# A change to a kernel

A Trainium2 kernel in Tile. Each change is traced through the code before it is run; then its result is given, and at the end why.

## The kernel

This version passes the check below. Parts that the changes do not touch are left out, as marked.

~~~python
import heapq
from contextlib import ExitStack
import concourse.bass as bass
import concourse.tile as tile
from concourse import mybir
from concourse.masks import make_identity
from concourse._compat import with_exitstack
F32 = mybir.dt.float32
F32R = mybir.dt.float32r
BF16 = mybir.dt.bfloat16
FP8 = mybir.dt.float8e4
AF = mybir.ActivationFunctionType
ALU = mybir.AluOpType
AX = mybir.AxisListType
PSUM = bass.MemoryType.PSUM
DRAM = bass.MemoryType.DRAM
P = 128
L = 256
H = 512
DI = 1024
NS = 16
NDT = DI // P
NH = 16
HD = 16
F = 2048
G = 2
NEG = 1000000.0
DSC = 0.25
MAGIC = 12582912.0
LN_EPS = 1e-5
Q_EPS = 1e-5
KROWS = 64
R0 = 2
RM = R0 + 3 * HD
UB = 4
BANKS = {"lg": 1, "mm": 1, "sc": 3}
VW = HD + 1
NB4 = 4
DB = P // NB4
HB = 6
PTB = 2
QKB = 4
WB = 2
DRB = 4
NSL = 32
PREP = -23.0
WSTAT, WQ0, WQ1 = -21.0, 2.0, 2.0
SOFT = -9.3
GATE = (21.4, 23.2, 27.6, 31.4)
OUTP = (25.2, 34.2)
ATT = 41.0
GLEAD = 4.0
WLEAD = (15.0, 7.0)
SLAG = 6
NORM = 82.5
FFN = 91.0
@with_exitstack
def decoder_kernel(ctx, tc, x, xT, ctx_in, mask, winT, wdtT, wbcT, wdpT, woutT, dvec, wqkvT, bqk, bv, wguT, wdnT, out):
    nc = tc.nc
    NB = x.shape[0]
    cp = ctx.enter_context(tc.tile_pool(name="const", bufs=1))
    mp = ctx.enter_context(tc.tile_pool(name="mamba", bufs=1))
    ap_ = ctx.enter_context(tc.tile_pool(name="attn", bufs=1))
    ps = ctx.enter_context(tc.tile_pool(name="ps", bufs=1, space=PSUM))
    dr = ctx.enter_context(tc.tile_pool(name="dram", bufs=1, space=DRAM))
    uid = [0]
    def nm(s):
        uid[0] += 1
        return f"{s}_{uid[0]}"
    def after(later, earlier, sync=False):
        k = mybir.DependencyClass.Sync if sync else mybir.DependencyClass.NoSync
        tc.add_manual_dep(later.ins, earlier.ins.name, mybir.DependencyInfo(k, mybir.DependencyReason.DATA), reason="order")
    def const(shape, dt, s):
        return cp.tile(shape, dt, tag=s, name=s)
    def mt(tag, shape, bufs, dt=F32):
        return mp.tile(shape, dt, tag=tag, name=nm(tag), bufs=bufs)
    def at(tag, shape, bufs, dt=F32):
        return ap_.tile(shape, dt, tag=tag, name=nm(tag), bufs=bufs)
    def qf(shape, dt=F32):
        return ap_.tile(shape, dt, tag="qf", name=nm("qf"), bufs=2)
    heap = []
    now = [0.0]
    def at_time(t, f):
        uid[0] += 1
        heapq.heappush(heap, (t, uid[0], f))
    def defer(dt, f):
        at_time(now[0] + dt, f)
    def wload(src, tag="wr", bufs=3, dt=F32):
        w = mp.tile(list(src.shape), dt, tag=tag, name=nm(tag), bufs=bufs)
        nc.sync.dma_start(out=w, in_=src)
        return w
    def mm_ps(shape, t):
        return ps.tile(shape, F32, tag=t, name=nm(t), bufs=BANKS[t])
    free = {t: [-1e9] * n for t, n in BANKS.items()}
    def chain(t, stages, tag=None, dur=0.0, n=1):
        def go():
            if tag:
                f = free[tag]
                wait = max(f[:n])
                if wait > now[0] + 1e-6:
                    at_time(wait, go)
                    return
                free[tag] = f[n:] + [now[0] + dur] * n
            for dt, fn in stages:
                if dt:
                    defer(dt, fn)
                else:
                    fn()
        at_time(t, go)
    ident = const([P, P], F32, "ident")
# ... lines 111 to 127 left out
    A = const([P, NDT, NB4, NS // NB4], F32, "A")
    for g in range(NB4):
        rep = mt("s", [P, DB, NB4], 3)
        nc.vector.tensor_copy(rep, ident[:, DB * g : DB * g + DB].unsqueeze(2).broadcast_to([P, DB, NB4]))
        p = mm_ps([P, NDT, NB4, NS // NB4], "lg")
        nc.tensor.matmul(
            p.rearrange("p t n j -> p (t n j)"), rep.rearrange("p d n -> p (d n)"), al.rearrange("p t s -> p (t s)"), start=True, stop=True
        )
        nc.vector.tensor_scalar(A[:, :, g, :], p[:, :, 0, :], place[:, 0:1], -1.0, ALU.mult, ALU.mult)
        for n in range(1, NB4):
            t = mt("tmp", [P, NDT, NS // NB4], 2)
            nc.vector.tensor_scalar(t, p[:, :, n, :], place[:, n : n + 1], -1.0, ALU.mult, ALU.mult)
            nc.vector.tensor_tensor(A[:, :, g, :], A[:, :, g, :], t, ALU.add)
    dA_t = []
    for i in range(2):
        t = ps.tile([P, 2, L], F32, tag=f"dA{i}", name=f"dA{i}", bufs=1)
        nc.vector.memset(t[:, :, 0:1], 0.0)
        dA_t.append(t)
    dA_i = [0]
    av_t = ps.tile([P, 2, L], F32, tag="av", name="av", bufs=1)
    avl = [None]
    vaug_f = const([P, 4, NH * VW + 16], F32, "vaug")
    nc.gpsimd.memset(vaug_f, 1.0)
    vaug = vaug_f[:, :, : NH * VW].rearrange("p s (h v) -> p s h v", v=VW)
    sqk_t = [dr.tile([2, NH, KROWS, H], F32, tag=f"sqk{i}", name=f"sqk{i}") for i in range(2)]
    mrow_q = dr.tile([6, NB, H], F32, tag="mrow_q", name="mrow_q")
    mrow_k = dr.tile([6, NB, H], F32, tag="mrow_k", name="mrow_k")
    wdt_t = const([P, NDT, P], F32, "wdt")
    wbc_t = const([P, NDT, 2 * NS], F32, "wbc")
    wqkv_t = const([P, 2, 768], F32, "wqkv")
    def setup_weights():
        nc.sync.dma_start(out=wdt_t, in_=wdtT)
        nc.sync.dma_start(out=wbc_t, in_=wbcT)
    bqk_t = const([P, 2, 2], F32, "bqk")
    bv_t = const([P, 256], F32, "bvt")
    def setup_mask():
        nc.sync.dma_start(out=wqkv_t, in_=wqkvT)
        nc.sync.dma_start(out=bqk_t, in_=bqk)
        nc.sync.dma_start(out=bv_t, in_=bv.broadcast_to([P, 256]))
        msk = qf([NB, 2, H])[:, 0, :]
        nc.sync.dma_start(out=msk, in_=mask.rearrange("b o t -> (b o) t"))
        g = qf([NB, 2, H])[:, 0, :]
        nc.vector.tensor_scalar(g, msk, -1.0, NEG / DSC, ALU.add, ALU.mult)
        for src, rq, rk in ((msk, (0, 1, 2), None), (g, (3, 4, 5), (0, 2, 1))):
            hi = mt("tmp", [NB, H], 2, F32R)
            nc.scalar.copy(hi, src)
            lo = mt("tmp", [NB, H], 2, F32R)
            nc.vector.tensor_tensor(lo, src, hi.bitcast(F32), ALU.subtract)
            for r, t in zip(rq, (hi, hi, lo)):
                nc.sync.dma_start(out=mrow_q[r], in_=t.bitcast(F32))
            if rk is not None:
                for r, t in zip(rk, (hi, hi, lo)):
                    nc.sync.dma_start(out=mrow_k[r], in_=t.bitcast(F32))
        o = at("pT", [KROWS, G, H], PTB)[:, 0, :]
        nc.vector.memset(o, 1.0)
        z = at("pT", [KROWS, G, H], PTB)[:, 0, :]
        nc.vector.memset(z, 0.0)
        for r, t in ((3, o), (4, z), (5, o)):
            nc.sync.dma_start(out=mrow_k[r], in_=t[0:NB, :])
        for i in range(2):
            for k, f_ in ((0, z), (1, o)):
                for r0, r1 in ((0, 2), (RM + 6, KROWS)):
                    n = r1 - r0
                    nc.sync.dma_start(
                        out=sqk_t[i][k, :, r0:r1, :].rearrange("h r t -> r h t"),
                        in_=f_[r0:r1, None, :].broadcast_to([n, NH, H]),
                    )
    gu_q = dr.tile([4, P, 2, 4 * 512], FP8, tag="gu_q", name="gu_q")
    dn_q = dr.tile([2, P, 2, 4 * 512], FP8, tag="dn_q", name="dn_q")
    wsc = const([P, 2], F32, "wsc")
    wiv = const([P, 2], F32, "wiv")
    wst = const([P, 24], F32, "wst")
    def w_load(j):
        c, r = divmod(j, 2)
        src = wguT[:, 2 * r : 2 * r + 2, c * 512 : (c + 1) * 512] if c < 8 else wdnT[:, (c - 8) * 4 + 2 * r : (c - 8) * 4 + 2 * r + 2, :]
        w = at("hq", [P, 2, 512], 4)
        nc.sync.dma_start(out=w, in_=src)
        return w
    def setup_w():
        W = {}
        def load(j):
            W[j] = w_load(j)
        def stat(j):
            nc.vector.tensor_reduce(wst[:, j : j + 1], W.pop(j), AX.XY, ALU.add, apply_absolute_value=True)
        def total():
            s2 = at("ws2", [P, 2], 1)
            nc.vector.tensor_reduce(s2[:, 0:1], wst[:, 0:16], AX.X, ALU.add)
            nc.vector.tensor_reduce(s2[:, 1:2], wst[:, 16:24], AX.X, ALU.add)
            pt = mm_ps([P, 512], "mm")
            ones = at("hq", [P, P], 4)
            nc.vector.memset(ones, 1.0)
            nc.tensor.matmul(pt[:, 0:2], ones, s2, start=True, stop=True)
            nc.vector.tensor_scalar(wsc[:, 0:1], pt[:, 0:1], 1.0 / (2 * F * H), Q_EPS, ALU.mult, ALU.max)
            nc.vector.tensor_scalar(wsc[:, 1:2], pt[:, 1:2], 1.0 / (F * H), Q_EPS, ALU.mult, ALU.max)
            nc.vector.reciprocal(wiv, wsc)
        def clip(j):
            w = W[j]
            k = 0 if j < 16 else 1
            nc.vector.tensor_scalar(w, w, wiv[:, k : k + 1], 1.0, ALU.mult, ALU.min)
            nc.vector.tensor_scalar(w, w, -1.0, MAGIC, ALU.max, ALU.add)
        def quant(j):
            c, r = divmod(j, 2)
            q = mt("fw", [P, 2, 512], 2, FP8)
            nc.scalar.activation(q, W.pop(j), AF.Identity, bias=nmag, saturate=False)
            dst = gu_q[c % 4][:, c // 4] if c < 8 else dn_q[(c - 8) // 2][:, c % 2]
            nc.sync.dma_start(out=dst[:, r * 1024 : (r + 1) * 1024], in_=q.rearrange("p a b -> p (a b)"))
        for j in range(24):
            t = WSTAT + 0.7 * j
            at_time(t - 1.3, lambda j=j: load(j))
            at_time(t, lambda j=j: stat(j))
            t = WQ0 + WQ1 * j
            at_time(t - 1.2, lambda j=j: load(j))
            at_time(t, lambda j=j: clip(j))
            at_time(t + 0.35, lambda j=j: quant(j))
        chain(WSTAT + 0.7 * 24 + 0.2, [(0, total)], "mm", 0.3)
    def layernorm(r, o, t):
        st = at("lst", [P, 2, 6], 2)
        mv = at("lmv", [P, 2, 2], 2)
        rs = at("lrs", [P, 2], 2)
        nb = at("lnb", [P, 2], 2)
        def stats(i):
            nc.vector.bn_stats(st[:, i, :], r[:, i, :])
            nc.vector.bn_aggr(mv[:, i, :], st[:, i, :])
        def small():
            nc.gpsimd.tensor_scalar(rs, mv[:, :, 1], LN_EPS, None, ALU.add)
            nc.gpsimd.tensor_tensor(rs, rs, mhalf, ALU.pow)
            nc.gpsimd.tensor_tensor(nb, mv[:, :, 0], rs, ALU.mult)
            nc.gpsimd.tensor_scalar(nb, nb, -1.0, None, ALU.mult)
        def scale(i):
            nc.scalar.activation(o[:, i, :], r[:, i, :], AF.Identity, bias=nb[:, i : i + 1], scale=rs[:, i : i + 1])
        for i in range(2):
            at_time(t + 0.2 * i, lambda i=i: stats(i))
            at_time(t + 1.0 + 0.2 * i, lambda i=i: scale(i))
        at_time(t + 0.5, small)
    S = [{} for _ in range(NB)]
    def xload(b):
        t = mt("xT", [P, 4, L], 2)
        nc.sync.dma_start(out=t, in_=xT[b].rearrange("(k p) l -> p k l", p=P))
        return t
    win_q, win_t, win_i = [], {}, [0]
    def win_next():
        if win_i[0] < len(win_q):
            _, c0, key = win_q[win_i[0]]
            win_t[key] = wload(winT[:, :, c0 : c0 + 2 * P], "win", WB)
            win_i[0] += 1
    def win_use(ps_t, xt, key):
        project(ps_t, xt, win_t.pop(key))
        defer(0.1, win_next)
    def project(ps_t, xt, ws):
        for i in range(2):
            for k in range(4):
                nc.tensor.matmul(ps_t[:, i, :], ws[:, k, i * P : (i + 1) * P], xt[:, k, :], start=k == 0, stop=k == 3)
    def prep(b):
        st = S[b]
        st["u"] = [None, None]
        T = b * NSL
        def load():
            st["xT"] = xload(b)
        def inproj(d0, t):
            V = {}
            win_q.append((t, d0 * P, (b, d0)))
            def mult():
                V["hs"] = mm_ps([P, 2, L], "lg")
                win_use(V["hs"], st["xT"], (b, d0))
            def first(i):
                if i == 0:
                    V["z"] = mt("tmp", [P, 2, L], 2)
                d = d0 + i
                nc.scalar.activation(V["z"][:, i, :], V["hs"][:, i, :], AF.Identity, bias=cw[:, d, 4:5], scale=cw[:, d, 3:4])
            def conv(i, j):
                z, hs, d, s = V["z"], V["hs"], d0 + i, 3 - j
                nc.vector.scalar_tensor_tensor(
                    z[:, i, s:], hs[:, i, : L - s], cw[:, d, j : j + 1], z[:, i, s:], ALU.mult, ALU.add
                )
            def tanh():
                nc.scalar.activation(V["hs"], V["z"], AF.Tanh)
            def silu():
                if d0 % 4 == 0:
                    st["u"][d0 // 4] = mt("u", [P, 4, L], UB)
                u = st["u"][d0 // 4][:, d0 % 4 : d0 % 4 + 2, :]
                nc.vector.scalar_tensor_tensor(u, V["hs"], 1.0, V["z"], ALU.add, ALU.mult)
            sg = [(0, mult), (1.75, tanh), (2.15, silu)]
            for i in range(2):
                sg.append((0.35 + 0.3 * i, lambda i=i: first(i)))
                for j in (2, 1, 0):
                    sg.append((0.7 + 0.5 * i + 0.15 * (2 - j), lambda i=i, j=j: conv(i, j)))
            chain(t, sg, "lg", 2.3)
        def dt_load():
            st["wdp"] = wload(wdpT, "wr", 1)
        def time_step():
            p = mm_ps([P, 512], "mm")
            for d in range(NDT):
                nc.tensor.matmul(p[:, :L], wdt_t[:, d, :], st["u"][d // 4][:, d % 4, :], start=d == 0, stop=d == NDT - 1)
            def store():
                st["ts"] = mt("ts", [P, L], 1)
                nc.scalar.copy(st["ts"], p[:, :L])
            defer(0.4, store)
        def bc():
            p2 = mm_ps([P, 512], "mm")
            for d in range(NDT):
                nc.tensor.matmul(p2[:32, :L], wbc_t[:, d, :], st["u"][d // 4][:, d % 4, :], start=d == 0, stop=d == NDT - 1)
            def store():
                bc = mt("bc", [32, L], 1)
                nc.scalar.copy(bc, p2[:32, :L])
                st["bcd"] = dr.tile([2 * NS, L], F32, tag="bcd", name=nm("bcd"), bufs=2)
                nc.scalar.dma_start(out=st["bcd"], in_=bc)
            defer(0.4, store)
        def bcast(k, o):
            t = mt(k, [P, NS // NB4, L], 2)
            src = st["bcd"][o : o + NS, :].rearrange("(n j) l -> n (j l)", n=NB4)
            nc.sync.dma_start(out=t, in_=src[None].broadcast_to([DB, NB4, NS // NB4 * L]))
            st[k] = t
        def softplus(hf, t):
            V = {}
            ds = (4 * hf, 4 * hf + 2)
            def mult(d):
                V["p", d] = mm_ps([P, 2, L], "mm")
                for i in range(2):
                    nc.tensor.matmul(V["p", d][:, i, :], st["wdp"][:, (d + i) * P : (d + i + 1) * P], st["ts"], start=True, stop=True)
            def bias(d):
                sp = mt("s", [P, 2, 2, L], 3)
                V["sp", d] = sp
                V["X", d], V["e", d] = sp[:, :, 0, :], sp[:, :, 1, :]
                for i in range(2):
                    nc.scalar.activation(V["X", d][:, i, :], V["p", d][:, i, :], AF.Identity, bias=dv[:, d + i, 6:7])
            def absv(d):
                nc.scalar.activation(V["e", d], V["X", d], AF.Abs)
                nc.scalar.activation(V["e", d], V["e", d], AF.Exp, scale=-1.0)
            def ln():
                V["ln"] = mt("s", [P, 2, 2, L], 3)
                for i, d in enumerate(ds):
                    nc.scalar.activation(V["ln"][:, i], V["e", d], AF.Ln, bias=1.0)
            def one(d):
                V["t"] = mm_ps([P, 2, L], "lg")
                nc.scalar.activation(V["t"], V["e", d], AF.Identity, bias=1.0)
            def rest(d):
                t, X, e = V["t"], V["X", d], V["e", d]
                nc.vector.scalar_tensor_tensor(t, t, 1.0, e, ALU.subtract, ALU.subtract)
                nc.vector.scalar_tensor_tensor(t, X, 0.0, t, ALU.max, ALU.subtract)
            def sums(d):
                t, e = V["t"], V["e", d]
                nc.vector.tensor_tensor(t, t, V["ln"][:, d // 2 % 2], ALU.add)
                nc.vector.tensor_tensor(e, t, st["u"][d // 4][:, d % 4 : d % 4 + 2, :], ALU.mult)
            def store(d):
                nc.scalar.copy(V["X", d], V["t"])
                if d == 0:
                    st["dtd"] = dr.tile([NDT, P, 2, L], F32, tag="dtd", name=nm("dtd"), bufs=3)
                q = st["dtd"][d : d + 2].rearrange("d p k l -> p d (k l)")
                nc.scalar.dma_start(out=q, in_=V["sp", d].rearrange("p d k l -> p d (k l)"))
            def two(d):
                sg = [(0, one), (0.25, rest), (0.6, sums), (0.9, store)]
                chain(now[0], [(dt, lambda f=f: f(d)) for dt, f in sg], "lg", 1.0)
            def lns():
                ln()
                for i, d in enumerate(ds):
                    at_time(now[0] + 0.3 + 1.1 * i, lambda d=d: two(d))
            def one_by_one(i):
                d = ds[i]
                sg = [(0, lambda: mult(d)), (0.45, lambda: bias(d)), (1.0, lambda: absv(d))]
                if i == 0:
                    sg.append((0.6, lambda: one_by_one(1)))
                else:
                    sg.append((1.5, lns))
                chain(now[0], sg, "mm", 0.6)
            at_time(t, lambda: one_by_one(0))
        at_time(T + PREP - 3, load)
        for d in range(0, NDT, 2):
            inproj(d, T + PREP + 3.25 * d / 2)
        t = PREP + 3.25 * 3 + 2.6
        chain(T + t, [(0, time_step)], "mm", 0.5)
        chain(T + t + 0.5, [(0, bc), (1.2, lambda: bcast("B", 0)), (2.0, lambda: bcast("C", NS))], "mm", 0.5)
        at_time(T + t + 0.5, dt_load)
        softplus(0, T + SOFT)
        softplus(1, T + SOFT + 9)
    def scan(b):
        st = S[b]
        H_ = {}
        def fetch(k):
            d, g = divmod(k, NB4)
            t = mt("dtr", [P, 2, L], DRB)
            src = st["dtd"][d, DB * g : DB * g + DB].rearrange("c k l -> c (k l)")
            nc.sync.dma_start(out=t, in_=src.unsqueeze(1).broadcast_to([DB, NB4, 2 * L]))
            st[("dtr", k)] = t
        def first(k):
            H_[k] = mt("h", [P, NS // NB4, L], HB)
            nc.gpsimd.tensor_tensor(H_[k], st["B"], st[("dtr", k)][:, None, 1].broadcast_to([P, NS // NB4, L]), ALU.mult)
        def decay(k, h2):
            d, g = divmod(k, NB4)
            for i in range(2):
                j = 2 * h2 + i
                nc.scalar.activation(dA_t[h2][:, i, 1:], st[("dtr", k)][:, 0, 1:], AF.Exp, scale=A[:, d, g, j : j + 1])
        def run(k, h2):
            seg = H_[k][:, 2 * h2 : 2 * h2 + 2, :].rearrange("p n l -> p (n l)")
            nc.vector.tensor_tensor_scan(seg, dA_t[h2].rearrange("p n l -> p (n l)"), seg, 0.0, ALU.mult, ALU.add)
        def weigh(k):
            st["hC"] = nc.gpsimd.tensor_tensor(H_[k], H_[k], st["C"], ALU.mult)
        def sums(d):
            st["red"] = red = mm_ps([P, 512], "mm")
            for j in range(NS // NB4):
                for g in range(NB4):
                    m = nc.tensor.matmul(
                        red[DB * g : DB * g + DB, :L], sel, H_[4 * d + g][:, j, :], start=j == 0, stop=j == NS // NB4 - 1, tile_position=(0, DB * g)
                    )
                    if j == 0 and g < NB4 - 1:
                        after(m, st["hC"], True)
        def skip(d):
            u = st["u"][d // 4][:, d % 4, :]
            nc.vector.scalar_tensor_tensor(u, u, dv[:, d, 5:6], st["red"][:, :L], ALU.mult, ALU.add)
        for k in range(NSL):
            t = b * NSL + k
            at_time(t - 3.85, lambda k=k: fetch(k))
            at_time(t - 0.75, lambda k=k: first(k))
            for h2 in range(2):
                at_time(t - 0.6 + 0.5 * h2, lambda k=k, h2=h2: decay(k, h2))
                at_time(t + 0.5 * h2, lambda k=k, h2=h2: run(k, h2))
            at_time(t + 0.8, lambda k=k: weigh(k))
            if k % NB4 == NB4 - 1:
                chain(t + 1.25, [(0, lambda k=k: sums(k // NB4)), (0.5, lambda k=k: skip(k // NB4))], "mm", 0.6)
    def attn(b):
        st = S[b]
        sqk = sqk_t[b % 2]
        T = b * NSL
        def load():
            st["ctx"] = wload(ctx_in[b].rearrange("(k p) t -> p k t", p=P), "wr", 1)
            st["ms"] = at("ms", [P, 4], 2)
            nc.sync.dma_start(out=st["ms"], in_=mask[b, 0].rearrange("(k p) -> p k", p=P))
            st["mb"] = at("mb", [P, H], 1)
            nc.sync.dma_start(out=st["mb"], in_=mask[b].broadcast_to([P, H]))
            st["so"] = dr.tile([NH, 2, 32, L], F32, tag="so", name=nm("so"), bufs=2)
            st["sr"] = dr.tile([NH, H], F32, tag="sr", name=nm("sr"), bufs=2)
        def mask_rows():
            for k, src in ((0, mrow_q), (1, mrow_k)):
                nc.sync.dma_start(
                    out=sqk[k, :, RM : RM + 6, :],
                    in_=src[:, b, :][None].broadcast_to([NH, 6, H]),
                )
        def qkproj(m, side, t):
            V = {}
            def mult():
                V["p"] = mm_ps([P, 512], "mm")
                for k in range(2):
                    src = st["x1"] if side == 0 else st["ctx"]
                    nc.tensor.matmul(V["p"], wqkv_t[:, k, 256 * side + m * P : 256 * side + (m + 1) * P], src[:, k, :], start=k == 0, stop=k == 1)
            def bias():
                p = V["p"]
                nc.vector.scalar_tensor_tensor(p, p, bqk_t[:, m, side : side + 1], st["mb"], ALU.add, ALU.mult)
            def hi():
                V["t"] = qf([P, 2, H], F32R)
                nc.scalar.copy(V["t"][:, 0, :], V["p"])
            def lo():
                nc.vector.tensor_tensor(V["t"][:, 1, :], V["p"], V["t"][:, 0, :].bitcast(F32), ALU.subtract)
            def store(s0, n):
                dst = sqk[side, m * 8 : m * 8 + 8, R0:RM, :].rearrange("h (d s) t -> h d s t", s=3)[:, :, s0 : s0 + n, :]
                nc.sync.dma_start(out=dst.rearrange("h d s t -> h d (s t)"), in_=V["t"][:, 0:n, :].rearrange("p s t -> p (s t)").bitcast(F32))
            sg = [(0, mult), (0.3, bias), (0.5, hi), (0.7, lo)]
            for s0, n in ((0, 2), (2, 1)) if side == 0 else ((1, 2), (0, 1)):
                sg.append((1.0, lambda s0=s0, n=n: store(s0, n)))
            chain(t, sg, "mm", 0.85)
        def vproj(s, t):
            V = {}
            def mult():
                V["p"] = mm_ps([P, 256], "mm")
                for k in range(2):
                    nc.tensor.matmul(V["p"], st["ctx"][:, k, s * P : (s + 1) * P], wqkv_t[:, k, 512:768], start=k == 0, stop=k == 1)
            def add():
                nc.vector.tensor_tensor(
                    vaug[:, s, :, 0:HD], V["p"].rearrange("p (h d) -> p h d", h=NH), bv_t.rearrange("p (h d) -> p h d", h=NH), ALU.add
                )
            def scale():
                v = vaug[:, s, :, 0:HD]
                nc.scalar.mul(v, v, st["ms"][:, s : s + 1])
            chain(t, [(0, mult), (0.3, add), (0.55, scale)], "mm", 0.4)
        def gated(d0, t):
            V = {}
            def load():
                st["xTg"] = xload(b)
            def mult():
                V["g"] = mm_ps([P, 2, L], "lg")
                win_use(V["g"], st["xTg"], (b, DI + d0))
            def tanh():
                V["t"] = mt("tmp", [P, 2, L], 2)
                nc.scalar.activation(V["t"], V["g"], AF.Tanh, scale=0.5)
            def silu():
                nc.vector.scalar_tensor_tensor(V["g"], V["t"], 1.0, V["g"], ALU.add, ALU.mult)
            def gate():
                u = st["u"][d0 // 4][:, d0 % 4 : d0 % 4 + 2, :]
                nc.vector.scalar_tensor_tensor(u, u, 0.5, V["g"], ALU.mult, ALU.mult)
            win_q.append((t, DI + d0 * P, (b, DI + d0)))
            if d0 == 0:
                at_time(t - GLEAD, load)
            w = 1.2 if d0 < 6 else 2.5
            chain(t, [(0, mult), (0.65, tanh), (1.0, silu), (w, gate)], "lg", w + 0.15)
        def outproj_load():
            xn = at("xres", [P, 2, H], 3)
            nc.sync.dma_start(out=xn, in_=x[b].rearrange("(k p) h -> p k h", p=P))
            st["x1"] = xn
        def wout_load(hf):
            st[("wout", hf)] = wload(woutT[:, 4 * hf : 4 * hf + 4, :], "wout", 1)
        def outproj(hf, lt, t):
            V = {}
            def mult():
                V["p"] = mm_ps([P, 512], "mm")
                for i in range(4):
                    nc.tensor.matmul(V["p"], st["u"][hf][:, i, lt * P : (lt + 1) * P], st[("wout", hf)][:, i, :], start=i == 0, stop=i == 3)
            def add():
                nc.vector.tensor_tensor(st["x1"][:, lt, :], V["p"], st["x1"][:, lt, :], ALU.add)
            chain(t, [(0, mult), (0.45, add)], "mm", 0.6)
        def fetch(g):
            t = ap_.tile([P, 2, H], F32, tag="qk", name=nm("qk"), bufs=QKB)
            nc.sync.dma_start(out=t, in_=sqk[:, 2 * g : 2 * g + 2].rearrange("s h r t -> (h r) s t"))
            st[("QS", g)] = (t[:, 0, :], t[:, 1, :])
            st[("mx", g)] = at("mx", [P, G, 4], 3)
        def score(lhs, rhs, j, c):
            rows = slice(KROWS * j, KROWS * (j + 1))
            p = mm_ps([P, 512], "sc")
            nc.tensor.matmul(
                p, lhs[rows, c * P : (c + 1) * P].bitcast(F32R), rhs[rows, :].bitcast(F32R), start=True, stop=True
            )
            return p
        def maxima(g, t):
            V = {}
            def split():
                V["d"] = dr.tile([2 * G, 4, P], F32, tag="mxd", name=nm("mxd"), bufs=3)
                mx = st[("mx", g)]
                V["l"] = ml = at("ml", [P, G, 2, 4], 2, F32R)
                nc.gpsimd.tensor_scalar(ml[:, :, 0, :], mx, -1.0, None, ALU.mult)
                nc.gpsimd.tensor_tensor(mx, mx, ml[:, :, 0, :].bitcast(F32), ALU.add)
                nc.gpsimd.tensor_scalar(ml[:, :, 1, :], mx, -1.0, None, ALU.mult)
            def flip():
                V["p"] = mm_ps([P, 512], "mm")
                nc.tensor.transpose(V["p"][: G * 8, :P], V["l"].rearrange("p a b c -> p (a b c)").bitcast(F32), ident)
            def store():
                m = at("mhl", [G * 8, P], 2)
                nc.scalar.copy(m, V["p"][: G * 8, :P])
                nc.scalar.dma_start(out=V["d"].rearrange("r c p -> (r c) p"), in_=m)
            def load():
                nc.sync.dma_start(out=st[("QS", g)][0][KROWS - 2 : KROWS + 2, :], in_=V["d"].rearrange("r c p -> r (c p)"))
            at_time(t, split)
            chain(t + 0.25, [(0, flip), (0.25, store), (0.9, load)], "mm", 0.4)
        def first_pass(g, c, t):
            V = {}
            def mult():
                QS, KS = st[("QS", g)]
                V["p"] = [score(QS, KS, j, c) for j in range(G)]
            def top():
                for j in range(G):
                    nc.vector.tensor_reduce(st[("mx", g)][:, j, c : c + 1], V["p"][j], AX.X, ALU.max)
            chain(t, [(0, mult), (0.22, top)], "sc", 0.4, 2)
        def second_pass(g, c, t):
            V = {}
            def mult():
                QS, KS = st[("QS", g)]
                V["p"] = [score(KS, QS, j, c) for j in range(G)]
            def exp():
                V["e"] = at("pT", [P, G, H], PTB)
                for j in range(G):
                    V["x"] = nc.scalar.activation(V["e"][:, j, :], V["p"][j], AF.Exp, scale=DSC)
            def values():
                av = av_t[:, g % 2, :]
                for j in range(G):
                    for t in range(2):
                        k = 2 * j + t
                        c0 = (G * g + j) * VW
                        m = nc.tensor.matmul(
                            av[32 * k : 32 * k + 32, :],
                            vaug_f[:, c, c0 : c0 + 32],
                            V["e"][:, j, t * L : (t + 1) * L],
                            start=c == 0,
                            stop=c == 3,
                            tile_position=(0, 32 * k),
                        )
                        if j < G - 1:
                            after(m, V["x"], True)
            def store():
                o = at("o", [P, L], 2)
                nc.scalar.copy(o, av_t[:, g % 2, :])
                dst = st["so"][G * g : G * g + G].rearrange("h t r l -> (h t r) l")
                nc.scalar.dma_start(out=dst, in_=o)
            sg = [(0, mult), (0.15, exp), (0.6, values)]
            if c == 3:
                sg.append((0.9, store))
            chain(t + 0.5, sg, "sc", 0.4, 2)
# ... lines 610 to 621 left out
        def norm_scale():
            rc = at("rc", [P, 64], 1)
            nc.vector.reciprocal(rc, st["sm"])
            nc.gpsimd.tensor_tensor(rc, rc, st["mr"], ALU.mult)
            defer(0.3, lambda: nc.sync.dma_start(out=st["sr"].rearrange("h (a e) -> (h a) e", a=8), in_=rc))
        def norm_load():
            for m in range(2):
                nc.sync.dma_start(out=st["no"][m][:, 1, :], in_=st["sr"][8 * m : 8 * m + 8, :][:, None, :].broadcast_to([8, HD, H]))
        def norm(m):
            x1 = st["x1"]
            oc, rb = (st["no"][m][:, k, :] for k in range(2))
            nc.gpsimd.tensor_tensor(oc, oc, rb, ALU.mult)
            nc.gpsimd.tensor_tensor(x1[:, m, :], oc, x1[:, m, :], ALU.add)
        def norm_end():
            layernorm(st["x1"], st["x1"], now[0])
            st["x2"] = st["x1"]
        for i in range(4):
            gated(2 * i, T + GATE[i])
        for hf in range(2):
            at_time(T + OUTP[hf] - WLEAD[hf], lambda hf=hf: wout_load(hf))
            for lt in range(2):
                outproj(hf, lt, T + OUTP[hf] + 0.7 * lt)
        at_time(T + OUTP[0] - 3, outproj_load)
        at_time(T + OUTP[1] - 1, load)
        at_time(T + OUTP[1], mask_rows)
        for m in range(2):
            qkproj(m, 1, T + OUTP[1] + 2.4 + 0.7 * m)
            qkproj(m, 0, T + ATT - 3.1 + 0.6 * m)
        at_time(T + OUTP[1] + 1.3, lambda: layernorm(st["x1"], st["x1"], now[0]))
        for g in range(NH // G):
            at_time(T + ATT + 4 * g - 1.0 if g == 0 else T + ATT + 4 * g - 3.6, lambda g=g: fetch(g))
            for c in range(4):
                t = T + ATT + 4 * g + c
                first_pass(g, c, t)
                second_pass(g, c, t + SLAG)
            maxima(g, T + ATT + 4 * g + 4.0)
        for s in range(4):
            vproj(s, T + ATT + SLAG - 1.6 + s)
        for dt, f in (
            (0.9, norm_sums), (1.9, norm_scale), (2.9, norm_load), (4.0, lambda: norm(0)), (4.5, lambda: norm(1)), (5.2, norm_end),
        ):
            at_time(T + NORM + dt, f)
    def ffn(b):
        st = S[b]
        T = b * NSL + FFN
        def quant_in(k):
            x2 = st["x2"]
            if k == 0:
                st["ax"], st["rx"] = at("fax", [P, 2], 1), at("frx", [P, 2], 1)
                nc.vector.tensor_reduce(st["ax"], x2, AX.X, ALU.max, apply_absolute_value=True)
            ax, rx = st["ax"], st["rx"]
            if k == 1:
                nc.gpsimd.tensor_scalar(ax, ax, Q_EPS, None, ALU.max)
                cc = at("fcc", [P, 2], 2)
                nc.gpsimd.tensor_scalar(cc, ax, wsc[:, 0:1], 1.0 / 127.0, ALU.mult, ALU.mult)
# ... lines 677 to 689 left out
        def flip_in(k):
            p = mm_ps([P, 512], "sc")
            for t in range(2):
                nc.tensor.transpose(p[:, t * P : (t + 1) * P], st["xq"][:, t, k * P : (k + 1) * P], ident)
            defer(0.25, lambda: nc.scalar.activation(st["xqT"][:, k, :], p[:, :L], AF.Identity, bias=nmag))
        def up_load(c):
            st[("wu", c)] = wload(gu_q[c].rearrange("p k (a b) -> p k a b", a=4), "fw", 2, FP8)
        def up(t, c, t0):
            V = {}
            def mult(k):
                V[k] = mm_ps([P, 512], "sc")
                for i in range(4):
                    nc.tensor.matmul(V[k], st["xqT"][:, i, t * P : (t + 1) * P], st[("wu", c)][:, k, i, :], start=i == 0, stop=i == 3)
            def tanh():
                if c == 0 and t == 0:
                    st["hq"] = [[None, None], [None, None]]
                if c % 2 == 0:
                    st["hq"][t][c // 2] = at("hq", [P, 2, 512], 4)
                V["h"] = st["hq"][t][c // 2][:, c % 2, :]
                nc.scalar.activation(V["h"], V[0], AF.Tanh, scale=st["hc"][:, t : t + 1])
            def silu():
                nc.vector.scalar_tensor_tensor(V["h"], V["h"], 1.0, V[0], ALU.add, ALU.mult)
            def prod():
                nc.vector.tensor_tensor(V["h"], V["h"], V[1], ALU.mult)
            chain(t0, [(0, lambda: mult(0)), (0.3, tanh), (0.5, silu)], "sc", 0.65)
            chain(t0 + 0.45, [(0, lambda: mult(1)), (0.4, prod)], "sc", 0.55)
        def quant_h(t, k):
            if k < 2:
                if k == 0:
                    st[("am2", t)] = at("fam2", [P, 2], 2)
                nc.vector.tensor_reduce(st[("am2", t)][:, k : k + 1], st["hq"][t][k], AX.XY, ALU.max, apply_absolute_value=True)
            if k == 2:
                am = at("fam", [P, 1], 1)
                nc.vector.tensor_reduce(am, st[("am2", t)], AX.X, ALU.max)
                c2 = st["c2"][:, t : t + 1]
                nc.vector.tensor_scalar(am, am, c2, Q_EPS, ALU.mult, ALU.max)
                sh = at("fsh", [P, 1], 2)
                nc.vector.reciprocal(sh, am)
                nc.vector.tensor_scalar(sh, sh, c2, 127.0, ALU.mult, ALU.mult)
                od = at("fod", [P, 1], 2)
                nc.vector.tensor_scalar(od, am, wsc[:, 1:2], 1.0 / 127.0, ALU.mult, ALU.mult)
                st[("od", t)], st[("sh", t)] = od, sh
            if k > 2:
                hb = st["hq"][t][k - 3]
                nc.scalar.activation(hb, hb, AF.Identity, bias=pmag, scale=st[("sh", t)])
        def flip(t, q):
            if q == 0:
                st[("hT", t)] = mt("s", [P, 16, P], 3, BF16)
            p = mm_ps([P, 512], "sc")
            for i in range(4):
                nc.tensor.transpose(p[:, i * P : (i + 1) * P], st["hq"][t][q // 2][:, q % 2, i * P : (i + 1) * P], ident)
            dst = st[("hT", t)][:, 4 * q : 4 * q + 4, :].rearrange("p a b -> p (a b)")
            defer(0.3, lambda: nc.scalar.activation(dst, p, AF.Identity, bias=nmag))
        def down_load(q):
            st[("wd", q)] = wload(dn_q[q].rearrange("p k (a b) -> p (k a) b", a=4), "fw", 2, FP8)
        def down(t):
            hT = st[("hT", t)]
            p = mm_ps([P, 512], "lg")
            for q in range(4):
                for i in range(4):
                    nc.tensor.matmul(p, hT[:, 4 * q + i, :], st[("wd", q // 2)][:, q % 2 * 4 + i, :], start=q + i == 0, stop=q == 3 and i == 3)
            def add():
                x2 = st["x2"]
                nc.vector.scalar_tensor_tensor(x2[:, t, :], p, st[("od", t)], x2[:, t, :], ALU.mult, ALU.add)
                if t == 1:
                    defer(0.3, fin)
            defer(1.1, add)
        def fin():
            layernorm(st["x2"], st["x2"], now[0])
            defer(1.8, lambda: nc.sync.dma_start(out=out[b].rearrange("(k p) h -> p k h", p=P), in_=st["x2"]))
        for k, dt in enumerate((0, 0.4, 0.8, 1.1)):
            at_time(T + dt, lambda k=k: quant_in(k))
        for k in range(4):
            chain(T + 1.6 + 0.5 * k, [(0, lambda k=k: flip_in(k))], "sc", 0.4)
            at_time(T + 4 + 2.5 * k - (2.0 if k < 2 else 2.4), lambda k=k: up_load(k))
            for t in range(2):
                up(t, k, T + 4 + 2.5 * k + 1.25 * t)
        E = T + 14
        for q in range(2):
            at_time(E + 0.2 * q, lambda q=q: down_load(q))
        for t in range(2):
            for k, dt in enumerate((0, 0.25, 0.5, 0.8, 1.05)):
                at_time(E + 2.2 * t + dt, lambda t=t, k=k: quant_h(t, k))
            for q in range(4):
                chain(E + 1.1 + 2.2 * t + 0.45 * q, [(0, lambda t=t, q=q: flip(t, q))], "sc", 0.45)
        chain(E + 3.3, [(0, lambda: down(0))], "lg", 1.3)
        chain(E + 5.5, [(0, lambda: down(1))], "lg", 1.3)
    at_time(PREP - 1, setup_weights)
    at_time(2.0, setup_mask)
    setup_w()
    for b in range(NB):
        prep(b)
        scan(b)
        attn(b)
        ffn(b)
    win_q.sort()
    for i in range(WB):
        at_time(PREP - 3 + 0.1 * i, win_next)
    with tc.manual_schedule():
        while heap:
            now[0], _, f = heapq.heappop(heap)
            f()
def _layout(v):
    import numpy as np
    def tile_k(w):
        k, m = w.shape
        return np.ascontiguousarray(w.reshape(k // P, P, m).transpose(1, 0, 2))
# ... lines 797 to 799 left out
    dvec = np.concatenate(
        [
            v["L0_attn_conv_w"],
            v["L0_attn_conv_b"][:, None],
            v["L0_attn_D"][:, None],
            v["L0_attn_b_dtproj"][:, None],
            v["L0_attn_A_log"],
        ],
# ... lines 808 to 828 left out
def _build(v):
# ... lines 830 to 833 left out
    for name, a in _layout(v):
        a = np.ascontiguousarray(a)
        arrays[f"in_{name}"] = a
        args.append(nc.dram_tensor(f"in_{name}", a.shape, mybir.dt.from_np(a.dtype), kind="ExternalInput").ap())
    args.append(nc.dram_tensor("out_0", v["x"].shape, F32, kind="ExternalOutput").ap())
# ... lines 839 to 841 left out
def kernel(**inputs):
    import numpy as np
    from concourse.bass_utils import run_bass_kernel_spmd
    v = {k: np.asarray(a) for k, a in inputs.items()}
    nc, arrays = _build(v)
    r = run_bass_kernel_spmd(nc, [arrays], core_ids=[0])
    return r.results[0]["out_0"]
~~~

## The check

Each version is built for the chip and then run in the instruction-level simulator with its race detector on. The run must end, and the outputs must be finite and agree with the reference within bounds. A version can fail by a data race, a semaphore race, a deadlock, NaN or inf, wrong values, a read of memory that it has not written, or a refusal by the build. The simulator fills memory that was never written with NaN and refuses most reads of bytes that still belong to an earlier tile. Tile gives a tile its slot at its first write; tiles of one tag take their slots in the order in which the code first writes them, while other ready work may be reordered; a deadlock over slots is found when the kernel is built.

## Change 1, to the kernel above

~~~diff
--- before.py
+++ after.py
@@ -29,9 +29,9 @@
 MAGIC = 12582912.0
 LN_EPS = 1e-5
 Q_EPS = 1e-5
-KROWS = 64
-R0 = 2
-RM = R0 + 3 * HD
+RM = 6 * HD
+RX = RM + 9
+KR = RX + 3
 UB = 4
 BANKS = {"lg": 1, "mm": 1, "sc": 3}
 VW = HD + 1
@@ -51,7 +51,7 @@
 ATT = 41.0
 GLEAD = 4.0
 WLEAD = (15.0, 7.0)
-SLAG = 6
+SLAG = 8
 NORM = 82.5
 FFN = 91.0
 @with_exitstack
@@ -149,9 +149,10 @@
     vaug_f = const([P, 4, NH * VW + 16], F32, "vaug")
     nc.gpsimd.memset(vaug_f, 1.0)
     vaug = vaug_f[:, :, : NH * VW].rearrange("p s (h v) -> p s h v", v=VW)
-    sqk_t = [dr.tile([2, NH, KROWS, H], F32, tag=f"sqk{i}", name=f"sqk{i}") for i in range(2)]
-    mrow_q = dr.tile([6, NB, H], F32, tag="mrow_q", name="mrow_q")
-    mrow_k = dr.tile([6, NB, H], F32, tag="mrow_k", name="mrow_k")
+    sqk_t = [dr.tile([NH, RM, 2, H], BF16, tag=f"sqk{i}", name=f"sqk{i}") for i in range(2)]
+    mrow = dr.tile([NB, KR - RM, 2, H], BF16, tag="mrow", name="mrow")
+    ident_b = const([P, P], BF16, "ident_b")
+    nc.vector.tensor_copy(ident_b, ident)
     wdt_t = const([P, NDT, P], F32, "wdt")
     wbc_t = const([P, NDT, 2 * NS], F32, "wbc")
     wqkv_t = const([P, 2, 768], F32, "wqkv")
@@ -168,30 +169,25 @@
         nc.sync.dma_start(out=msk, in_=mask.rearrange("b o t -> (b o) t"))
         g = qf([NB, 2, H])[:, 0, :]
         nc.vector.tensor_scalar(g, msk, -1.0, NEG / DSC, ALU.add, ALU.mult)
-        for src, rq, rk in ((msk, (0, 1, 2), None), (g, (3, 4, 5), (0, 2, 1))):
-            hi = mt("tmp", [NB, H], 2, F32R)
-            nc.scalar.copy(hi, src)
-            lo = mt("tmp", [NB, H], 2, F32R)
-            nc.vector.tensor_tensor(lo, src, hi.bitcast(F32), ALU.subtract)
-            for r, t in zip(rq, (hi, hi, lo)):
-                nc.sync.dma_start(out=mrow_q[r], in_=t.bitcast(F32))
-            if rk is not None:
-                for r, t in zip(rk, (hi, hi, lo)):
-                    nc.sync.dma_start(out=mrow_k[r], in_=t.bitcast(F32))
-        o = at("pT", [KROWS, G, H], PTB)[:, 0, :]
-        nc.vector.memset(o, 1.0)
-        z = at("pT", [KROWS, G, H], PTB)[:, 0, :]
-        nc.vector.memset(z, 0.0)
-        for r, t in ((3, o), (4, z), (5, o)):
-            nc.sync.dma_start(out=mrow_k[r], in_=t[0:NB, :])
-        for i in range(2):
-            for k, f_ in ((0, z), (1, o)):
-                for r0, r1 in ((0, 2), (RM + 6, KROWS)):
-                    n = r1 - r0
-                    nc.sync.dma_start(
-                        out=sqk_t[i][k, :, r0:r1, :].rearrange("h r t -> r h t"),
-                        in_=f_[r0:r1, None, :].broadcast_to([n, NH, H]),
-                    )
+        for src, rq, rk in ((msk, ((0, 3, 5), (1, 4), (2,)), None), (g, ((6,), (7,), (8,)), ((0, 1, 2), (3, 4), (5,)))):
+            r = src
+            for k in range(3):
+                part = mt("tmp", [NB, 2, H], 2, BF16)[:, 0, :]
+                nc.scalar.copy(part, r)
+                for row in rq[k]:
+                    nc.sync.dma_start(out=mrow[:, row, 0, :], in_=part)
+                if rk is not None:
+                    for row in rk[k]:
+                        nc.sync.dma_start(out=mrow[:, row, 1, :], in_=part)
+                if k < 2:
+                    d = at("pT", [NB, G, H], PTB)[:, 0, :]
+                    nc.vector.tensor_tensor(d, r, part, ALU.subtract)
+                    r = d
+        for k, v in ((0, 0.0), (1, 1.0)):
+            c = mt("tmp", [NB, 2, H], 2, BF16)[:, 0, :]
+            nc.vector.memset(c, v)
+            for row in range(6 if k else 9, 12):
+                nc.sync.dma_start(out=mrow[:, row, k, :], in_=c)
     gu_q = dr.tile([4, P, 2, 4 * 512], FP8, tag="gu_q", name="gu_q")
     dn_q = dr.tile([2, P, 2, 4 * 512], FP8, tag="dn_q", name="dn_q")
     wsc = const([P, 2], F32, "wsc")
@@ -455,12 +451,6 @@
             nc.sync.dma_start(out=st["mb"], in_=mask[b].broadcast_to([P, H]))
             st["so"] = dr.tile([NH, 2, 32, L], F32, tag="so", name=nm("so"), bufs=2)
             st["sr"] = dr.tile([NH, H], F32, tag="sr", name=nm("sr"), bufs=2)
-        def mask_rows():
-            for k, src in ((0, mrow_q), (1, mrow_k)):
-                nc.sync.dma_start(
-                    out=sqk[k, :, RM : RM + 6, :],
-                    in_=src[:, b, :][None].broadcast_to([NH, 6, H]),
-                )
         def qkproj(m, side, t):
             V = {}
             def mult():
@@ -468,21 +458,23 @@
                 for k in range(2):
                     src = st["x1"] if side == 0 else st["ctx"]
                     nc.tensor.matmul(V["p"], wqkv_t[:, k, 256 * side + m * P : 256 * side + (m + 1) * P], src[:, k, :], start=k == 0, stop=k == 1)
+                V["t"] = qf([P, 4, H], BF16)
             def bias():
                 p = V["p"]
                 nc.vector.scalar_tensor_tensor(p, p, bqk_t[:, m, side : side + 1], st["mb"], ALU.add, ALU.mult)
-            def hi():
-                V["t"] = qf([P, 2, H], F32R)
-                nc.scalar.copy(V["t"][:, 0, :], V["p"])
-            def lo():
-                nc.vector.tensor_tensor(V["t"][:, 1, :], V["p"], V["t"][:, 0, :].bitcast(F32), ALU.subtract)
-            def store(s0, n):
-                dst = sqk[side, m * 8 : m * 8 + 8, R0:RM, :].rearrange("h (d s) t -> h d s t", s=3)[:, :, s0 : s0 + n, :]
-                nc.sync.dma_start(out=dst.rearrange("h d s t -> h d (s t)"), in_=V["t"][:, 0:n, :].rearrange("p s t -> p (s t)").bitcast(F32))
-            sg = [(0, mult), (0.3, bias), (0.5, hi), (0.7, lo)]
-            for s0, n in ((0, 2), (2, 1)) if side == 0 else ((1, 2), (0, 1)):
-                sg.append((1.0, lambda s0=s0, n=n: store(s0, n)))
-            chain(t, sg, "mm", 0.85)
+            def part(k):
+                nc.scalar.copy(V["t"][:, k, :], V["p"])
+            def rest(k):
+                o = V["p"] if k == 0 else V["t"][:, 2, :]
+                nc.vector.tensor_tensor(o, V["p"], V["t"][:, k, :], ALU.subtract)
+            def store(r0, n, k):
+                dst = sqk[m * 8 : m * 8 + 8, :, side, :].rearrange("h (d s) t -> (h d) s t", s=6)[:, r0 : r0 + n, :]
+                src = V["t"][:, 0:n, :] if side == 0 else V["t"][:, k : k + 1, :].broadcast_to([P, n, H])
+                nc.sync.dma_start(out=dst, in_=src)
+            sg = [(0, mult), (0.3, bias), (0.45, lambda: part(0)), (0.6, lambda: rest(0)), (0.75, lambda: part(1)), (0.88, lambda: rest(1))]
+            for r0, n, k in ((5, 1, 0), (3, 2, 0), (0, 3, 0)) if side == 0 else ((0, 3, 0), (3, 2, 1), (5, 1, 2)):
+                sg.append((1.2, lambda r0=r0, n=n, k=k: store(r0, n, k)))
+            chain(t, sg, "mm", 1.0)
         def vproj(s, t):
             V = {}
             def mult():
@@ -533,42 +525,42 @@
                 nc.vector.tensor_tensor(st["x1"][:, lt, :], V["p"], st["x1"][:, lt, :], ALU.add)
             chain(t, [(0, mult), (0.45, add)], "mm", 0.6)
         def fetch(g):
-            t = ap_.tile([P, 2, H], F32, tag="qk", name=nm("qk"), bufs=QKB)
-            nc.sync.dma_start(out=t, in_=sqk[:, 2 * g : 2 * g + 2].rearrange("s h r t -> (h r) s t"))
-            st[("QS", g)] = (t[:, 0, :], t[:, 1, :])
+            t = ap_.tile([KR, G, 2, H], BF16, tag="qk", name=nm("qk"), bufs=QKB)
+            v = t.rearrange("r h s t -> r h (s t)")
+            nc.sync.dma_start(out=v[RM:], in_=mrow[b].rearrange("r s t -> r (s t)")[:, None, :].broadcast_to([KR - RM, G, 2 * H]))
+            nc.sync.dma_start(out=v[:RM], in_=sqk[G * g : G * g + G].rearrange("h r s t -> r h (s t)"))
+            st[("QS", g)] = t
             st[("mx", g)] = at("mx", [P, G, 4], 3)
-        def score(lhs, rhs, j, c):
-            rows = slice(KROWS * j, KROWS * (j + 1))
+        def score(g, side, j, c):
+            qk = st[("QS", g)]
             p = mm_ps([P, 512], "sc")
-            nc.tensor.matmul(
-                p, lhs[rows, c * P : (c + 1) * P].bitcast(F32R), rhs[rows, :].bitcast(F32R), start=True, stop=True
-            )
+            nc.tensor.matmul(p, qk[:, j, side, c * P : (c + 1) * P], qk[:, j, 1 - side, :], start=True, stop=True)
             return p
         def maxima(g, t):
             V = {}
             def split():
-                V["d"] = dr.tile([2 * G, 4, P], F32, tag="mxd", name=nm("mxd"), bufs=3)
+                V["d"] = dr.tile([G, 3, 4, P], BF16, tag="mxd", name=nm("mxd"), bufs=3)
                 mx = st[("mx", g)]
-                V["l"] = ml = at("ml", [P, G, 2, 4], 2, F32R)
-                nc.gpsimd.tensor_scalar(ml[:, :, 0, :], mx, -1.0, None, ALU.mult)
-                nc.gpsimd.tensor_tensor(mx, mx, ml[:, :, 0, :].bitcast(F32), ALU.add)
-                nc.gpsimd.tensor_scalar(ml[:, :, 1, :], mx, -1.0, None, ALU.mult)
+                V["l"] = ml = at("ml", [P, G, 3, 4], 2, BF16)
+                for k in range(3):
+                    nc.gpsimd.tensor_scalar(ml[:, :, k, :], mx, -1.0, None, ALU.mult)
+                    if k < 2:
+                        nc.gpsimd.tensor_tensor(mx, mx, ml[:, :, k, :], ALU.add)
             def flip():
                 V["p"] = mm_ps([P, 512], "mm")
-                nc.tensor.transpose(V["p"][: G * 8, :P], V["l"].rearrange("p a b c -> p (a b c)").bitcast(F32), ident)
+                nc.tensor.matmul(V["p"][: G * 12, :P], V["l"].rearrange("p a b c -> p (a b c)"), ident_b, start=True, stop=True)
             def store():
-                m = at("mhl", [G * 8, P], 2)
-                nc.scalar.copy(m, V["p"][: G * 8, :P])
-                nc.scalar.dma_start(out=V["d"].rearrange("r c p -> (r c) p"), in_=m)
+                m = at("mhl", [G * 12, P], 2, BF16)
+                nc.scalar.copy(m, V["p"][: G * 12, :P])
+                nc.scalar.dma_start(out=V["d"].rearrange("h r c p -> (h r c) p"), in_=m)
             def load():
-                nc.sync.dma_start(out=st[("QS", g)][0][KROWS - 2 : KROWS + 2, :], in_=V["d"].rearrange("r c p -> r (c p)"))
+                nc.sync.dma_start(out=st[("QS", g)][RX:KR, :, 0, :], in_=V["d"].rearrange("h r c p -> r h (c p)"))
             at_time(t, split)
-            chain(t + 0.25, [(0, flip), (0.25, store), (0.9, load)], "mm", 0.4)
+            chain(t + 0.4, [(0, flip), (0.25, store), (0.9, load)], "mm", 0.4)
         def first_pass(g, c, t):
             V = {}
             def mult():
-                QS, KS = st[("QS", g)]
-                V["p"] = [score(QS, KS, j, c) for j in range(G)]
+                V["p"] = [score(g, 0, j, c) for j in range(G)]
             def top():
                 for j in range(G):
                     nc.vector.tensor_reduce(st[("mx", g)][:, j, c : c + 1], V["p"][j], AX.X, ALU.max)
@@ -576,8 +568,7 @@
         def second_pass(g, c, t):
             V = {}
             def mult():
-                QS, KS = st[("QS", g)]
-                V["p"] = [score(KS, QS, j, c) for j in range(G)]
+                V["p"] = [score(g, 1, j, c) for j in range(G)]
             def exp():
                 V["e"] = at("pT", [P, G, H], PTB)
                 for j in range(G):
@@ -643,7 +634,6 @@
                 outproj(hf, lt, T + OUTP[hf] + 0.7 * lt)
         at_time(T + OUTP[0] - 3, outproj_load)
         at_time(T + OUTP[1] - 1, load)
-        at_time(T + OUTP[1], mask_rows)
         for m in range(2):
             qkproj(m, 1, T + OUTP[1] + 2.4 + 0.7 * m)
             qkproj(m, 0, T + ATT - 3.1 + 0.6 * m)
@@ -785,7 +775,7 @@
     win_q.sort()
     for i in range(WB):
         at_time(PREP - 3 + 0.1 * i, win_next)
-    with tc.manual_schedule():
+    with tc.manual_schedule(engines={mybir.EngineType.SP,mybir.EngineType.Pool}):
         while heap:
             now[0], _, f = heapq.heappop(heap)
             f()
~~~

### Trace

1. The diff, in order.
- Constants: `RM` = 96, `RX` = 105, `KR` = 108; `SLAG` 6→8.
- DRAM: `sqk_t` becomes bf16 `[NH, 96, 2, H]`; `mrow` `[NB, 12, 2, H]` replaces two tensors. In SBUF, `ident_b` is added.
- `setup_mask`: bf16 parts in tag "tmp", remainders in "pT", rows 0..11 of `mrow`.
- `mask_rows` and its schedule line are removed.
- `qkproj`: tag "qf" as `[P, 4, H]` bf16, three parts, stores at +1.2 (was +1.0), "mm" held 1.0 (was 0.85).
- `fetch`, `score`: one bf16 tile of 108 partitions, two loads, K = 108.
- `maxima`: three bf16 parts, a matmul with `ident_b`, chain at t + 0.4 (was 0.25).
- `manual_schedule` is given SP and Pool.

2. Does `mrow` get every byte? Side 0: msk gives rows 0,3,5 / 1,4 / 2, g gives 6,7,8, and the zero tile gives 9..11. Side 1: g gives 0,1,2 / 3,4 / 5, and ones give `range(6, 12)`. All 24 rows are filled. Row products are m0g0, m1g0, m2g0, m0g1, m1g1, m0g2, then g times one: the old sum. This closes on the `for row in range(6 if k else 9, 12)` line.

3. Are the projection rows paired correctly? In `(d s)` with s=6, side 0 gets s=5: q0; s=3,4: q0,q1; s=0..2: q0,q1,q2. Side 1 gets k0 three times, k1 twice, k2 once. The six largest products appear once each. The merge `(h d)` holds: 16·6·2·512 = 98304 elements, equal to the head stride 96·2·512. `rest(0)` writes fp32 back to PSUM, and each VectorE instruction has one PSUM input, as the Trainium skill's PSUM page requires. `rest(1)` fills part 2 before its stores.

4. Sizes: "qf" 4·512·2 = 4096 bytes, as before; "qk" 2·2·512·2 = 4096, as before; "tmp" 2048, as before. `ident_b` adds 256 bytes, while two "mhl" buffers shrink by 256 each. No space question remains.

5. `maxima`: `ml` viewed as `[P, 24]` against `ident_b` gives 24×128 fp32, in the order head, part, chunk. `V["d"]` is `[G,3,4,P]`, and the load view `[3, G, 512]` matches rows 105..107, side 0. Rows 105..107 are zero in the first pass through `mrow`, and side 1 holds ones. The operands are legal bf16, and Pool touches only SBUF.

6. Does `SLAG` = 8 overrun the four "qk" slots? The last second pass of group g starts at 4g+3+8.5 = 4g+11.5 after `ATT`; fetch g+4 is at 4g+12.4. That fits nominally. `vproj` moves with `SLAG`, so its distance to the previous batch's `values` stays 1.6. `ctx` lives to about 51, and the next "wr" load is at 53.85.

7. Does the longer "mm" hold push the q stores past the first fetch? Dependencies follow the order in which the heap emits code, so this order matters. Fetch 0 is emitted at T+41−1.0 = T+40.0 and reads heads 0 and 1, that is, m=0. Its side 0 store is emitted 1.2 after the chain really starts. "mm" has one bank, and a blocked `go` is put back at the bank's free time.

Batch 0, when a batch 1 exists:
- `sums` of batch 1, k=3: 32+3+1.25 = 36.25, dur 0.6, free at 36.85.
- `qkproj(0, 1)` asked at 34.2+2.4 = 36.6, starts 36.85, free at 37.85.
- `qkproj(1, 1)` asked at 37.3, starts 37.85, free at 38.85.
- `qkproj(0, 0)` asked at 41−3.1 = 37.9, starts 38.85.
- Its three stores are emitted at 38.85+1.2 = 40.05.

The fetch at 40.0 is emitted before all three.

8. Is there earlier "mm" load that changes this? `outproj` occupies 34.2–34.8 and 34.9–35.5; batch 1's second softplus and k=31's `sums` finish near 33.5. Nothing shifts 36.25.

Old constants, same run: 36.85→37.7→38.55, store at 39.55, before 40.0. So the passing code keeps the order by its numbers.

9. A middle batch has also `maxima` of the previous batch, g=6, at 41+24+4.4−32 = 37.4. `qkproj(1, 1)` was queued at 37.3 and goes first, to 38.85; `maxima` runs to 39.25; `qkproj(0, 0)` starts at 39.25 and stores at 40.45. With the old numbers `maxima` came at 37.25, ahead, and the store landed at 39.95. For the last batch there are no later `sums`: 36.6→37.6→38.6, `maxima` to 39.0, store at 40.2. Every batch misses 40.0 when `NB` is at least 2. With `NB` = 1 the store would be at 39.8. `NB` is `x.shape[0]`, whose value is not printed, but the `b % 2` buffers and the overlap between batches point to several.

10. What does fetch 0 then read? For batch 0, the side 1 stores into `sqk_t[0]` were emitted at 36.85+1.2 and 37.85+1.2. Side 0 of heads 0 and 1 has no earlier writer: `setup_mask` no longer touches `sqk`, and only `qkproj(0, 0)` writes those bytes. The load `v[:RM]` covers both sides of all 96 rows. The later store is only a write after that read, so it is ordered behind the fetch instead of ahead of it, and no data race arises. Batch 1 meets the same in `sqk_t[1]`; later batches would read q from two batches earlier.

Could freer ordering of other engines repair this? Fetch and stores are both `nc.sync` DMAs, and SP is named in `engines`. Nothing orders the store first. The unwritten rows are NaN.

11. Remaining places: group 1 is fetched at 41.4, after 40.05, so only group 0 is hit early. The last "so" store is nominally at 81.4, ahead of `norm_sums` at 83.4 (body left out). How `manual_schedule` treats the engines not named is builder behaviour, and nothing is rested on it.

12. Weighing: the row algebra, sizes and slot lifetimes hold. The fault certain for any multi-batch run is the fetch of group 0 emitted ahead of the q stores that fill it: a read of never-written DRAM in batch 0. It should be met as a read of unwritten memory, with NaN in the scores as its alternative face. The forecast is a failure of kind G, with E the nearest alternative.

Verdict before the run: it reads memory that it has not written, or goes out of bounds (chance of passing: 12 in 100).

### Result

The version produced NaN or inf.

~~~text
NonfiniteError: sqk0_154 has 98304 nan elements, 50%
~~~

## Trying a fix

Steps 7 to 10 found this. In `sqk0_154`, the fetch of group 0 reads 2·96·2·512 = 196608 elements, and 98304, the 50% named, are side 0 of heads 0 and 1, whose stores come at 40.05 or 40.45. The fetch must follow them, yet precede `first_pass` at 41.0.

~~~diff
--- before.py
+++ after.py
@@ -640,5 +640,5 @@
         at_time(T + OUTP[1] + 1.3, lambda: layernorm(st["x1"], st["x1"], now[0]))
         for g in range(NH // G):
-            at_time(T + ATT + 4 * g - 1.0 if g == 0 else T + ATT + 4 * g - 3.6, lambda g=g: fetch(g))
+            at_time(T + ATT + 4 * g - (0.2 if g == 0 else 3.6), lambda g=g: fetch(g))
             for c in range(4):
                 t = T + ATT + 4 * g + c
~~~

Fetch 0 is now emitted at T+40.8, behind the q stores of m=0 at 40.05, 40.2 or 40.45, so the load depends on them. It stays before `first_pass` at 41.0 and fetch 1 at 41.4. The stores of m=1 feed group 4, fetched only at 53.4. The build had passed, and a later load adds little slot pressure. The remaining risk is a value or race fault in code never reached, such as the three-part maxima; it seems smaller than the chance of passing. Chance of passing: 84 in 100.

The patched version read memory that it had not written, or went out of bounds.

~~~text
RuntimeError: Attempt to read data for sbuf tensor u_8845_5511 (id: 734) accessed memory that's potentially conflicting with
  - u_7345_1985 (line 76, id: 325)
~~~

### A second try, on top of the first

The first fault is gone; one that it hid shows. `u_8845_5511` is read where bytes still belong to `u_7345`: likely batch 4 or later, as the value of `NB` is not printed. In times modulo 32, `down` of batch b-4 holds "lg" 14.55 to 17.15, so `inproj` takes 17.15 to 19.45, then d0=6 starts at 19.45 and `silu` writes at 21.6. `time_step` is asked at 21.35 and reads that half. Formerly `maxima` at 21.25 held "mm" to 21.65, delaying it past `silu`; `chain(t + 0.4, ...)` asks at 21.4, too late. `time_step` needs its own distance; restoring 0.25 would leave the order to a neighbour's hold.

~~~diff
--- before.py
+++ after.py
@@ -390,5 +390,5 @@
         for d in range(0, NDT, 2):
             inproj(d, T + PREP + 3.25 * d / 2)
-        t = PREP + 3.25 * 3 + 2.6
+        t = PREP + 3.25 * 3 + 3.0
         chain(T + t, [(0, time_step)], "mm", 0.5)
         chain(T + t + 0.5, [(0, bc), (1.2, lambda: bcast("B", 0)), (2.0, lambda: bcast("C", NS))], "mm", 0.5)
~~~

`time_step` is asked at 21.75, behind `silu` at 21.6 even with no hold on "mm"; with `maxima` ahead it starts at 21.8. Its copy at 22.2 and the `wdp` load at 22.25 precede the softplus matmuls, which move from 22.7 to 22.8 at most, and `bcast` still runs well before the scan. No tile grows. The risk is another order that held only by a neighbour's hold, or drift on "sc" under `SLAG` = 8; neither is seen in the printed lines. Chance of passing: 79 in 100.

The patched version passed the check.

The passing run confirms both time shifts together; the second was never run without the first, and the patched version was not run on a chip. The patch cures both orders and keeps change 1 whole. It gives up 0.8 of lead on fetch 0 and 0.4 on `time_step`. Both orders still rest on times: the fetch by 0.35, `time_step` by 0.15 where "mm" is free. That batch 4 was hit guesses at the omitted `NB`.

## Why change 1 failed

The rule comes from the code: under the heap a read gets whatever was emitted before it. Two orders here held by times alone. Before the change the shorter "mm" hold and the earlier store, 0.85 and +1.0, kept the Q stores ahead of `fetch(0)`.

The second order is that the last `silu` of a batch must be emitted before `time_step`, which reads all eight blocks of `u`. Those two sit in chains on different tags, "lg" and "mm", so neither waits for the other. When `down` delays the "lg" chain, only a hold on "mm" could delay `time_step` as well. Before the change `maxima` gave that hold, by 0.05.

A chip would be harmed too (not run): the load is emitted ahead of the stores, so batch 0 would take whatever DRAM held, and a third batch would take Q rows from two batches earlier.

The trace in hindsight. The first cause was right. Step 7 decided it, and step 10 named batch 0, side 0. Recounted, 39.55, 40.45, 39.95, 40.2 and 39.8 all hold.

A false point, step 12: "It should be met as a read of unwritten memory, with NaN in the scores as its alternative face". The report is `NonfiniteError`, and it names `sqk0_154`, the DRAM tensor itself, rather than scores.

The trace missed the second fault. The diff item in step 1, "chain at t + 0.4 (was 0.25)", was followed only into the Q stores in step 9, not to `time_step` at 21.35 modulo 32.

Step 9 left `NB` open; `NB` = 1 stores at 39.8, in time, so the first result points to at least two batches. The replay of the second needs `down` of four batches earlier, so it likely points to at least five. Step 11 rested nothing on the unlisted engines, and its group 1 fetch at 41.4 is indeed late enough.

To carry over. When a change moves a chain's start, lengthens a bank's hold or delays a store in a schedule ordered by numeric times, replay the queue of every tag involved over several batches, and check that every producer is still emitted before its reader, those of untouched code included.
